# A change to a kernel

A Trainium2 kernel in Tile for eight cores. Each change is traced through the code before it is run; then its result is given, and at the end why.

## The inputs

From the reference program:

~~~python
kernel_name = 'mk_adaln_ffn_d2_seqx_r4_a8d453'
~~~

The reference program's inputs, by name, type and shape, before any split over the cores:

~~~text
x: bfloat16 [16, 256, 256]
cond_1024: bfloat16 [16, 256]
L0_cond_router_W: bfloat16 [512, 8]
L0_cond_router_bias: bfloat16 [8]
L0_cond_w1: bfloat16 [256, 512]
L0_cond_w3: bfloat16 [256, 512]
L0_cond_w2: bfloat16 [512, 256]
L0_cond_W1e: bfloat16 [8, 256, 256]
L0_cond_W2e: bfloat16 [8, 256, 256]
L0_ffn_gamma: bfloat16 [256]
L0_ffn_beta: bfloat16 [256]
L0_ffn_w_q: bfloat16 [2048, 256]
L0_ffn_keys: bfloat16 [8, 64, 2, 128]
L0_ffn_key_in: bfloat16 [4096, 256]
L0_ffn_key_out: bfloat16 [4096, 256]
L1_cond_Wx: bfloat16 [256, 1024]
L1_cond_Wh: bfloat16 [256, 1024]
L1_cond_b: bfloat16 [1024]
L1_ffn_ln1_g: bfloat16 [256]
L1_ffn_ln1_b: bfloat16 [256]
L1_ffn_w_qkv: bfloat16 [256, 768]
L1_ffn_b_qkv: bfloat16 [768]
L1_ffn_w_o: bfloat16 [256, 256]
L1_ffn_b_o: bfloat16 [256]
L1_ffn_ln2_g: bfloat16 [256]
L1_ffn_ln2_b: bfloat16 [256]
L1_ffn_gate_w: bfloat16 [256, 8]
L1_ffn_gate_b: bfloat16 [8]
L1_ffn_W1: bfloat16 [8, 256, 1024]
L1_ffn_b1: bfloat16 [8, 1024]
L1_ffn_W2: bfloat16 [8, 1024, 256]
L1_ffn_b2: bfloat16 [8, 256]
~~~

## The kernel

This version passes the check below. Parts that the changes do not touch are left out, as marked.

~~~python
import concourse.bass as bass
import concourse.tile as tile
from concourse import mybir
from concourse.masks import make_identity
A = mybir.ActivationFunctionType
O = mybir.AluOpType
dt = mybir.dt
AX = mybir.AxisListType
F32, F16, BF = dt.float32, dt.float16, dt.bfloat16
RSQRT2 = 0.7071067811865476
def input_shard_spec():
    ax = ("core_a", "core_b", "hbm")
    return {"x": (ax, None, None), "cond_1024": (ax, None)}
def kernel(tc, ins, outs, dbg=None):
    nc = tc.nc
    out = outs[0]
    P = 128
    mm = nc.tensor.matmul
    V, S, G = nc.vector, nc.scalar, nc.gpsimd
    from contextlib import ExitStack
    es = ExitStack()
    with es:
        cp = es.enter_context(tc.sbuf_pool(name="const", bufs=1))
# ... lines 24 to 44 left out
        def load(name, src, shape, eng=None, pat=None, reg=None, **kw):
# ... lines 46 to 77 left out
        wh = load("wh", "L1_cond_Wh", [P, 2, 1024], pat="(k p) n -> p k n", p=P)
# ... lines 79 to 95 left out
        V.tensor_copy(out=idh[:], in_=idb[:])
# ... lines 97 to 102 left out
        V.tensor_copy(out=iota8[:], in_=io[:, 0:8])
        iota1 = cp.tile([P, 64], F16, name="iota1")
        V.tensor_copy(out=iota1[:], in_=io[:])
# ... lines 106 to 108 left out
        V.tensor_copy(out=selb[:], in_=idh[0:8, 0:8].unsqueeze(2).broadcast_to([8, 8, P]))
# ... lines 110 to 119 left out
        V.tensor_copy(out=cnd[:], in_=cps0[:].rearrange("p (s k) -> p k s", s=2))
        condB = cp.tile([P, 2, P], BF, name="condB")
        V.tensor_copy(out=condB[:].rearrange("p k (s t) -> p k s t", s=2),
                      in_=cnd[:].unsqueeze(3).broadcast_to([P, 2, 2, 64]))
# ... lines 124 to 151 left out
        V.tensor_tensor(out=rsel[:], in0=rs[:], in1=rbias[:].unsqueeze(1).broadcast_to([P, 4, 8]), op=O.add)
# ... lines 153 to 156 left out
        V.tensor_tensor(out=msk[:], in0=rsel[:], in1=rmx[:, :, 1:2].broadcast_to([P, 4, 8]), op=O.is_ge)
        rg = w1p.tile([P, 4, 8], F32, name="rg")
        V.tensor_tensor(out=rg[:], in0=rs[:], in1=msk[:], op=O.mult)
        den = w1p.tile([P, 4], F32, name="den")
        V.tensor_reduce(out=den[:], in_=rg[:], op=O.add, axis=AX.X)
        flag = w1p.tile([P, 4], F32, name="flag")
        V.tensor_scalar(out=flag[:], in0=den[:], scalar1=1e-9, scalar2=None, op0=O.is_gt)
        rcp = w1p.tile([P, 4], F32, name="rcp")
        V.tensor_scalar(out=rcp[:], in0=den[:], scalar1=1e-9, scalar2=None, op0=O.add)
        V.reciprocal(out=rcp[:], in_=rcp[:])
        V.tensor_tensor(out=rcp[:], in0=rcp[:], in1=flag[:], op=O.mult)
        V.tensor_scalar(out=flag[:], in0=flag[:], scalar1=-0.5, scalar2=0.5, op0=O.mult, op1=O.add)
        V.tensor_tensor(out=rg[:], in0=rg[:], in1=rcp[:].unsqueeze(2).broadcast_to([P, 4, 8]), op=O.mult)
        V.tensor_tensor(out=msk[:], in0=msk[:], in1=flag[:].unsqueeze(2).broadcast_to([P, 4, 8]), op=O.mult)
        comb = w1p.tile([P, 4, 8], F16, name="comb")
        V.tensor_tensor(out=comb[:], in0=rg[:], in1=msk[:], op=O.add)
        vecT = cp.tile([P, 80], F32, name="vecT")
# ... lines 174 to 202 left out
        V.tensor_copy(out=vecT[:], in_=vps[:])
# ... lines 204 to 224 left out
        def m_part(q):
            for kt in range(2):
                mp = big("mp", [P, 8, 64])
                for h in range(8):
                    mm(mp[:, h, :], lhsT=wq[:, q * 8 + h, 128 * kt:128 * kt + 128],
                       rhs=kyT[:, h, :].rearrange("p (k q) -> p q k", q=2)[:, q, :], start=True, stop=True)
                S.activation(M[:, kt, 512 * q:512 * q + 512], mp[:].rearrange("p a b -> p (a b)"), A.Copy)
        xc = cp.tile([P, 2, 512], F16, name="xc")
# ... lines 233 to 236 left out
        V.tensor_scalar(out=gam3[:], in0=vecT[:, 4:6], scalar1=1.0 / 3.0, scalar2=None, op0=O.mult)
        for m in range(2):
            y = big("yc")
            for k in range(4):
                mm(y[:], lhsT=w2[:, k, 128 * m:128 * m + 128], rhs=hsh[:, k, :], start=(k == 0), stop=False)
            for k in range(16):
                mm(y[:], lhsT=w2e[:, k, 128 * m:128 * m + 128], rhs=hex_[:, k, :], start=False, stop=(k == 15))
            V.bn_stats(out=st[:, m, :], in_=y[:])
            V.bn_aggr(out=mv[:, m, :], in_=st[:, m, :])
            S.activation(xcf[:, m, :], y[:], A.Copy)
            S.activation(xc[:, m, :], y[:], A.Copy, scale=1.0 / 3.0)
# ... lines 248 to 251 left out
        V.tensor_copy(out=mvs[:], in_=mv[:].rearrange("p a b -> p (a b)"))
# ... lines 253 to 259 left out
        def t1mm(c, g, n):
            gp = big("gp", [P, n, P])
            for j in range(n):
                l = n * g + j
                for k in range(2):
                    mm(gp[:, j, :], lhsT=kinT[:, k, 128 * l:128 * l + 128], rhs=xc[:, k, 128 * c:128 * c + 128], start=(k == 0), stop=(k == 1))
            return gp
        def t1tile(c, g0, g1):
            for g in range(g0, g1):
                S.activation(t1all[:, 4 * g:4 * g + 4, 128 * c:128 * c + 128], t1mm(c, g, 4)[:], A.Gelu)
        def t1_ops(ops, c):
            for g in range(16):
# ... lines 272 to 276 left out
                ops("PE", 430, f, [], [key])
                ops("ACT", 270, lambda K=K, er=er: S.activation(er[:], K["t"][:], A.Erf, scale=RSQRT2), [key], ["er%d" % (g % 2)])
                ops("DVE", 335, lambda K=K, er=er, g=g: V.scalar_tensor_tensor(out=t1all[:, 2 * g:2 * g + 2, 128 * c:128 * c + 128], in0=er[:], scalar=1.0, in1=K["t"][:], op0=O.add, op1=O.mult),
                    ["er%d" % (g % 2), key], ["t1%d.%d" % (c, g)])
        ms.__exit__(None, None, None)
        with tc.collective(replica_groups=[list(range(8))], shared_outs=[allmv[:]], sems=1) as cc:
            (recv,) = cc.sems
            cc.remote_dma_broadcast_einops(allmv[:], mvs[:], remote_sem=recv, repeat="R p f -> S p R f")
            cc.wait_inc(recv, 16, acquire=[allmv[:]])
        ms = tc.manual_schedule(engines={E_.PE, E_.Activation, E_.DVE, E_.Pool})
        ms.__enter__()
        mu = w1p.tile([P, 4], F32, name="mu")
        V.tensor_reduce(out=mu[:], in_=allmv[:].rearrange("p r f -> p f r"), op=O.add, axis=AX.X)
        dm = w1p.tile([P, 8, 4], F32, name="dm")
        V.scalar_tensor_tensor(out=dm[:], in0=allmv[:], scalar=8.0, in1=mu[:].unsqueeze(1).broadcast_to([P, 8, 4]), op0=O.mult, op1=O.subtract)
        V.tensor_tensor(out=dm[:], in0=dm[:], in1=dm[:], op=O.mult)
        vm = w1p.tile([P, 4], F32, name="vm")
        V.tensor_reduce(out=vm[:], in_=dm[:].rearrange("p r f -> p f r"), op=O.add, axis=AX.X)
        var = w1p.tile([P, 2], F32, name="var")
        V.scalar_tensor_tensor(out=var[:], in0=vm[:, 0:4:2], scalar=1.0 / 64.0, in1=mu[:, 1:4:2], op0=O.mult, op1=O.add)
        V.tensor_scalar(out=var[:], in0=var[:], scalar1=0.125 / 9.0, scalar2=1e-5, op0=O.mult, op1=O.add)
        bsc = w1p.tile([P, 2], F32, name="bsc")
        G.tensor_tensor(out=bsc[:], in0=var[:], in1=eps[:, 0:2], op=O.pow)
        V.tensor_tensor(out=bsc[:], in0=bsc[:], in1=gam3[:], op=O.mult)
        bof = w1p.tile([P, 2], F32, name="bof")
        V.tensor_tensor(out=bof[:], in0=mu[:, 0:4:2], in1=bsc[:], op=O.mult)
        V.scalar_tensor_tensor(out=bof[:], in0=bof[:], scalar=-0.125, in1=vecT[:, 6:8], op0=O.mult, op1=O.add)
        def xnpart(c0, c1, e_):
            for m in range(2):
                e_.tensor_scalar(out=xn[:, m, c0:c1], in0=xcf[:, m, c0:c1], scalar1=bsc[:, m:m + 1], scalar2=bof[:, m:m + 1], op0=O.mult, op1=O.add)
# ... lines 307 to 309 left out
        x1T = cp.tile([P, 2, 512], F16, name="x1T")
        xW = cp.tile([P, 4, 8, P], F16, name="xW")
        gm = [0, 1, 2, 3, 4, 5, 6, 7]
        assert R1[0] <= 65536 - 4608 - 512 and R2[0] <= mark and R2b[0] <= mark + 32768, (R1, R2, mark, R2b)
# ... lines 314 to 318 left out
        class Ops:
            def __init__(self):
                self.l = []
            def __call__(self, eng, cost, fn, r=(), w=(), nb=-1):
                self.l.append([eng, cost, fn, tuple(r), tuple(w), nb])
            def run(self, a=0, b=None):
                for o_ in self.l[a:b]:
                    o_[2]()
        nhead = {}
        def peer_ops(c, parts):
            ops = Ops()
# ... lines 330 to 349 left out
            for q in range(2):
                for k in range(2):
                    def f(q=q, k=k):
                        if k == 0:
                            alloc("sp.%d" % q)
                        mm(K["sp.%d" % q][:], lhsT=xn[:, k, cs], rhs=M[:, k, 512 * q:512 * q + 512], start=(k == 0), stop=(k == 1))
                    ops("PE", 430, f, [], [u + "ps.sp%d" % q])
            for q in range(2):
                for h in range(8):
                    ops("DVE", 133, lambda q=q, h=h: V.max(out=sv[:, q, h, :], in_=K["sp.%d" % q][:, 64 * h:64 * h + 64]),
                        [u + "ps.sp%d" % q], ["sv%d%d" % (q, h)])
                for h in range(8):
                    ops("DVE", 137, lambda q=q, h=h: V.max_index(out=si[:, q, h, :], in_max=sv[:, q, h, :], in_values=K["sp.%d" % q][:, 64 * h:64 * h + 64]),
                        [u + "ps.sp%d" % q, "sv%d%d" % (q, h)], ["si%d%d" % (q, h)])
            for g in range(4):
                hs = slice(2 * g, 2 * g + 2)
                ops("DVE", 202, lambda hs=hs: V.tensor_tensor(out=gr[:, hs], in0=sv[:, 0, hs].unsqueeze(3).broadcast_to([P, 2, 8, 8]),
                                                              in1=sv[:, 1, hs].unsqueeze(2).broadcast_to([P, 2, 8, 8]), op=O.add),
                    ["sv%d%d" % (q, h) for q in range(2) for h in range(2 * g, 2 * g + 2)], ["gr%d" % g])
            for h in range(8):
                ops("DVE", 133, lambda h=h: V.max(out=tv[:, h, :], in_=grf[:, h, :]), ["gr%d" % (h // 2)], ["tv%d" % h])
            for h in range(8):
                ops("DVE", 137, lambda h=h: V.max_index(out=ti[:, h, :], in_max=tv[:, h, :], in_values=grf[:, h, :]),
                    ["gr%d" % (h // 2), "tv%d" % h], ["ti%d" % h])
# ... lines 374 to 376 left out
            ops("DVE", 140, lambda: V.tensor_tensor(out=td[:], in0=tv[:], in1=tv[:, :, 0:1].broadcast_to([P, 8, 8]), op=O.subtract), tvs, ["td"])
            ops("DVE", 100, lambda: V.tensor_scalar(out=ab[:, 0, :], in0=tif, scalar1=3, scalar2=None, op0=O.logical_shift_right), tis, ["ab0"])
            ops("DVE", 100, lambda: V.tensor_scalar(out=ab[:, 1, :], in0=tif, scalar1=7, scalar2=None, op0=O.bitwise_and), tis, ["ab1"])
            ops("ACT", 150, lambda: S.activation(e0[:], td[:], A.Tanh, scale=0.5), ["td"], ["e0"])
            nhead["th"] = len(ops.l)
            ops("DVE", 190, lambda: V.tensor_copy(out=sif[:], in_=si[:]), ["si%d%d" % (q, h) for q in range(2) for h in range(8)], ["sif"])
            for q in range(2):
                for g in range(4):
                    ops("DVE", 202, lambda q=q, g=g: V.tensor_tensor(
                        out=oh[:, q, 2 * g:2 * g + 2].rearrange("p h j a -> p (h j) a"),
                        in0=ab[:, q, 16 * g:16 * g + 16].unsqueeze(2).broadcast_to([P, 16, 8]),
                        in1=iota8[:].unsqueeze(1).broadcast_to([P, 16, 8]), op=O.is_equal), ["ab%d" % q], ["oh%d%d" % (q, g)])
            for q in range(2):
                for g in range(4):
                    ops("Pool", 330, lambda q=q, g=g: G.tensor_tensor(
                        out=oh[:, q, 2 * g:2 * g + 2], in0=oh[:, q, 2 * g:2 * g + 2],
                        in1=sif[:, q, 2 * g:2 * g + 2].unsqueeze(2).broadcast_to([P, 2, 8, 8]), op=O.mult),
                        ["sif", "oh%d%d" % (q, g)], ["oh%d%d" % (q, g)])
            ops("DVE", 105, lambda: V.tensor_scalar(out=e1[:], in0=e0[:], scalar1=-1.0, scalar2=1.0, op0=O.mult, op1=O.add), ["e0"], ["e1"])
            for g in range(2):
                ops("DVE", 270, lambda g=g: V.reciprocal(out=e1[:, 4 * g:4 * g + 4], in_=e1[:, 4 * g:4 * g + 4]), ["e1"], ["e1r%d" % g])
            ops("DVE", 135, lambda: V.scalar_tensor_tensor(out=e0[:], in0=e0[:], scalar=1.0, in1=e1[:], op0=O.add, op1=O.mult), ["e0", "e1", "e1r0", "e1r1"], ["e0"])
            ops("DVE", 130, lambda: V.tensor_reduce(out=zz[:], in_=e0[:], op=O.add, axis=AX.X), ["e0"], ["zz"])
            ops("DVE", 125, lambda: V.reciprocal(out=zz[:], in_=zz[:]), ["zz"], ["zz"])
            ops("DVE", 135, lambda: V.scalar_tensor_tensor(out=pk[:, 2, :].rearrange("p (h j) -> p h j", h=8), in0=e0[:], scalar=1.0 if c < 2 else 0.5,
                                                           in1=zz[:].unsqueeze(2).broadcast_to([P, 8, 8]), op0=O.mult, op1=O.mult), ["e0", "zz"], ["pk2"])
# ... lines 403 to 407 left out
                    ops("DVE", 202, lambda q=q, g=g: red(q, g), ["oh%d%d" % (q, g)], ["pk%d%d" % (q, g)])
            nhead["pp"] = len(ops.l)
            for s in range(2):
                ss = slice(64 * s, 64 * s + 64)
                def f(s=s, ss=ss):
                    alloc("pp.%d" % s, [P, 3, 64])
                    for j in range(3):
                        mm(K["pp.%d" % s][ss, j, :], lhsT=pk[ss, j, :], rhs=idh[ss, ss], start=True, stop=True)
                ops("PE", 320, f, ["pk%d%d" % (q, g) for q in range(2) for g in range(4)] + ["pk2"], [u + "ps.pp%d" % s])
                ops("DVE", 260, lambda s=s, ss=ss: V.tensor_copy(out=pT[ss], in_=K["pp.%d" % s][ss]), [u + "ps.pp%d" % s], ["pT%d" % s])
            out_ops = [ops]
            for pi, (a, b) in enumerate(parts):
                ops = Ops()
                out_ops.append(ops)
# ... lines 422 to 429 left out
        def peer_part(ops, c, pi, a, b, pT, K):
# ... lines 431 to 436 left out
            for q in range(a // 16, b // 16):
                qs = slice(16 * q, 16 * q + 16)
                for r in range(4):
                    rs_ = slice(16 * r, 16 * r + 16)
                    yk = "Y%d.%d" % (q, r)
                    ops("DVE", 202, lambda qs=qs, rs_=rs_: V.tensor_tensor(out=Y[:, rs_, qs], in0=iota3[:, rs_, qs], in1=pT[:, 1, qs].unsqueeze(1).broadcast_to([P, 16, 16]),
                                                                           op=O.is_equal), ["pT0", "pT1"], [yk])
                    we, wn, wc = (G, "Pool", 620) if r % 2 and c else (V, "DVE", 202)
                    ops(wn, wc, lambda qs=qs, rs_=rs_, we=we: we.tensor_tensor(out=Y[:, rs_, qs], in0=Y[:, rs_, qs], in1=pT[:, 2, qs].unsqueeze(1).broadcast_to([P, 16, 16]),
                                                                               op=O.mult), ["pT0", "pT1", yk], [yk])
                for g2 in range(8 * q, 8 * q + 8):
                    g2s = slice(2 * g2, 2 * g2 + 2)
                    ops("DVE", 202, lambda g2s=g2s: V.tensor_tensor(out=X[:, g2s], in0=iota1[:].unsqueeze(1).broadcast_to([P, 2, 64]),
                                                                    in1=pT[:, 0, g2s].unsqueeze(2).broadcast_to([P, 2, 64]), op=O.is_equal),
                        ["pT0", "pT1"], ["X%d" % g2])
            for g in range(a // 16, b // 16):
                for s in range(2):
                    ss = slice(64 * s, 64 * s + 64)
                    key = "wp.%d%d" % (s, g)
                    for q in range(4):
                        def f(s=s, g=g, q=q, ss=ss, key=key):
                            if q == 0:
                                alloc(key, [P, 16, 32])
                            for t in range(4 * q, 4 * q + 4):
                                tt = 16 * g + t
                                for hf in range(2):
                                    mm(K[u + key][64 * hf:64 * hf + 64, t, :], lhsT=X[ss, tt, :], rhs=Y[ss, 32 * hf:32 * hf + 32, tt],
                                       start=True, stop=True, skip_group_check=True)
                        tq = 4 * g + q
                        ops("PE", 220, f, ["X%d" % (2 * tq), "X%d" % (2 * tq + 1), *["Y%d.%d" % (g, r) for r in range(4)]], [u + "ps." + key])
                    for q in range(2):
                        ops("ACT", 270, lambda s=s, g=g, q=q, key=key: S.activation(
                            Wd[:, :, 64 * s + 16 * g + 8 * q:64 * s + 16 * g + 8 * q + 8].rearrange("p l t -> p t l"), K[u + key][:, 8 * q:8 * q + 8], A.Copy),
# ... lines 470 to 472 left out
            for g in range(32 // nl):
                gl = slice(nl * g, nl * g + nl)
                for s in range(2):
                    ops("DVE", 135, lambda gl=gl, s=s: V.tensor_tensor(out=Hv[:, gl, s, ts], in0=t1v[:, gl, c, s, ts], in1=Wv[:, gl, s, ts], op=O.mult),
                        wds + (["t1%d.%d" % (c, g2) for g2 in range(nl * g // 2, (nl * g + nl + 1) // 2)] if c > 1 else []), ["H%d.%s.%d" % (l, q, s) for l in range(nl * g, nl * g + nl) for q in blk])
            for m in range(2):
                for g in range(32 // nl):
                    def f(m=m, g=g):
                        if m == 0 and g == 0:
                            alloc("up.0", [P, 2, 2, n])
                        for l in range(nl * g, nl * g + nl):
                            mm(K[u + "up.0"][:, m], lhsT=kout[:, l, 128 * m:128 * m + 128], rhs=Hv[:, l, :, ts], start=(l == 0), stop=(l == 31))
                    ops("PE", 215, f, ["H%d.%s.%d" % (l, q, s) for l in range(nl * g, nl * g + nl) for q in blk for s in range(2)], [u + "ps.up"])
            for m in range(2):
                ops("DVE", 80 + 2 * n, lambda m=m: V.tensor_tensor(out=x1v[:, m, c, :, ts], in0=K[u + "up.0"][:, m], in1=xTv[:, m, c, :, ts], op=O.add),
                    [u + "ps.up"], ["x1T%d%d.%d" % (c, m, pi)])
            for hf in range(2):
                key = "xp.%d" % hf
                def f(hf=hf, key=key):
                    alloc(key, [P, 4, 2, n])
                    mm(K[u + key][:].rearrange("p j s t -> p j (s t)"), lhsT=lb[:, hf], rhs=idb[0:4, 0:4].unsqueeze(2).broadcast_to([4, 4, 2 * n]), start=True, stop=False, skip_group_check=True)
                ops("PE", 7 * n + 110, f, ["x1T%d0.%d" % (c, pi), "x1T%d1.%d" % (c, pi)], [u + "ps." + key])
                for j in range(4):
                    def f(hf=hf, j=j, key=key):
                        m = gm[4 * hf + j]
                        for k in range(2):
                            mm(K[u + key][:, j], lhsT=wx[:, k, 128 * m:128 * m + 128], rhs=x1v[:, k, c, :, ts], start=False, stop=(k == 1 and j == 3), skip_group_check=True)
                    ops("PE", (54 if n < 64 else 107) * 2 + 4, f, ["x1T%d0.%d" % (c, pi), "x1T%d1.%d" % (c, pi)], [u + "ps." + key])
                for q in range(2):
                    ops("ACT", 60 + 4 * n, lambda hf=hf, q=q, key=key: S.activation(xWv[:, c, 4 * hf + 2 * q:4 * hf + 2 * q + 2, :, ts].rearrange("p m s t -> p (m s) t"),
# ... lines 503 to 518 stand in the diff
                    i = self.n
                    self.n += 1
                    self.eng[i] = eng
                    deps = set()
                    for k in r:
                        if k in self.lastw:
                            deps.add(self.lastw[k])
                        self.readers.setdefault(k, []).append(i)
                    for k in w:
                        if k in self.lastw:
                            deps.add(self.lastw[k])
                        deps.update(self.readers.get(k, ()))
                        self.lastw[k] = i
                        self.readers[k] = []
                    deps.discard(i)
                    ps = [k for k in (*r, *w) if "ps." in k]
                    for k in ps:
                        self.users[k] = self.users.get(k, 0) + 1
                    self.q.append((i, eng, cost, fn, deps, nb, ps, self.grp, deadline))
            def ready(self, d, eng):
                if d not in self.done:
                    return 1e18
                return self.done[d] + (self.SAME if self.eng[d] == eng else self.LAT)[self.eng[d]]
            def run_free(self, hooks):
                free = dict(PE=0.0, ACT=0.0, DVE=0.0, Pool=0.0)
                keyof = {i: k for k, i in self.lastw.items()}
                while self.q:
                    best, seen, first = None, set(), self.q[0][7]
                    for idx, (i, eng, cost, fn, deps, nb, ps, grp, dl) in enumerate(self.q[:700]):
                        if any(d not in self.done for d in deps):
                            continue
                        st = max([free[eng]] + [self.ready(d, eng) for d in deps])
                        if best is not None and st >= best[0]:
                            continue
                        if any(k not in self.free_at for k in ps):
                            lim = self.maxps - (0 if grp == first else 1)
                            held = sorted(v for v in self.free_at.values() if v > st)
                            if len(held) >= lim:
                                if held[len(held) - lim] >= 1e17:
                                    continue
                                st = held[len(held) - lim]
                                if best is not None and st >= best[0]:
                                    continue
                        best = (st, idx)
                    st, idx = best
                    i, eng, cost, fn, deps, nb, ps, grp, dl = self.q.pop(idx)
                    fn()
                    free[eng] = self.done[i] = st + cost
                    for k in ps:
                        self.users[k] -= 1
# ... lines 569 to 574 stand in the diff
                cur, end = base + a, base + b
                if eng == "Pool":
                    cur = max(cur, self.pool_t)
                moved = True
                while moved and self.q:
                    moved = False
                    first = max(self.q[0][7], 2)
                    for idx, (i, e, cost, fn, deps, nb, ps, grp, dl) in enumerate(self.q[:400]):
                        if e != eng or nb > t or cur + cost > end and not (eng == "Pool" and cur < end):
                            continue
                        st = max([cur] + [self.ready(d, eng) for d in deps])
                        if st > cur + 130 or st + cost > end and eng != "Pool":
                            continue
                        new = [k for k in ps if k not in self.free_at]
                        if new:
                            live = sum(1 for v in self.free_at.values() if v > cur)
                            if live >= self.maxps - (0 if grp == first else 1):
                                continue
                        fn()
                        cur = st + cost
                        self.done[i] = cur
                        for k in ps:
                            self.users[k] -= 1
                            self.free_at[k] = 1e18 if self.users[k] else self.done[i] + self.LAT[eng]
                        del self.q[idx]
                        moved = True
                        break
                if eng == "Pool":
# ... lines 603 to 644 stand in the diff
            it.fill(t, "A1")
            it.fill(t, "G1")
            it.fill(t + 1, "D1") if t < 255 else None
        RK = [kin_off + 2048]
        kT = at(RK, [P, 4, 512], F16, "kT")
        qT = at(RK, [P, 4, 512], F16, "qT")
        nTa = at(RK, [P, 2, 512], F16, "nTa")
        vp = at(RK, [P, 4, 16, 17], F16, "vp")
        assert RK[0] <= kin_off + 16384
        wkq = cp.tile([P, 2, 2, 16, 32], F16, name="wkq")
        wv = cp.tile([P, 2, 256], F16, name="wv")
        bpad = cp.tile([1, 2, 16, 32], F16, name="bpad")
        bvr = cp.tile([1, 256], F16, name="bvr")
        biasT = cp.tile([P, 8], F32, name="biasT")
        mxp = cp.tile([P, 4, 4, 16], F32, name="mxp")
        mxk = cp.tile([P, 4, 16], F32, name="mxk")
        Ex = [cp.tile([P, 16, 32], F16, name="Ex%d" % i) for i in range(2)]
        l1b = cp.tile([P, 2], BF, name="l1b")
        V.tensor_copy(out=l1b[:], in_=vecT[:, 10:12])
        onesh = cp.tile([1, P], F16, name="onesh")
# ... lines 665 to 668 left out
        def l1init_ops(ops):
            K = {}
            t1k = ["t1%d.%d" % (c, g) for c in (2, 3) for g in range(16)]
            ops("Pool", 300, lambda: G.memset(vp[:, :, :, 16:17], 1.0), t1k, ["vp0"], nb=65)
            for i in range(2):
                ops("Pool", 600, lambda i=i: G.memset(Ex[i][:], 0.0), [], ["Ex%d" % i], nb=65)
            ops("Pool", 1740, lambda: G.memset(wkq[:], 0.0), [], ["wkq"], nb=40)
            ops("Pool", 200, lambda: G.memset(bpad[:], 0.0), [], ["bpad"], nb=40)
            ops("Pool", 100, lambda: G.memset(bpad[:, 1, :, 16:17], 1.0), ["bpad"], ["bpad1"])
            for k in range(2):
                g_ = vecT[:, 8 + k:9 + k]
                hd = lambda a: a.rearrange("p (h d) -> p h d", h=16)
                ops("Pool", 800, lambda k=k, g_=g_: G.tensor_scalar(out=wkq[:, k, 0, :, 0:16], in0=hd(wqkv[:, k, 0:256]), scalar1=g_, scalar2=0.25, op0=O.mult, op1=O.mult), ["wkq"], ["wq%d" % k])
                ops("Pool", 800, lambda k=k, g_=g_: G.tensor_scalar(out=wkq[:, k, 1, :, 0:16], in0=hd(wqkv[:, k, 256:512]), scalar1=g_, scalar2=None, op0=O.mult), ["wkq"], ["wk%d" % k])
                ops("Pool", 800, lambda k=k, g_=g_: G.tensor_scalar(out=wv[:, k, :], in0=wqkv[:, k, 512:768], scalar1=g_, scalar2=None, op0=O.mult), [], ["wv%d" % k], nb=40)
            for j in range(3):
                js = slice(256 * j, 256 * j + 256)
                def f(j=j, js=js):
                    K[j] = big("bp", [1, 256])
                    for k in range(2):
                        mm(K[j][:], lhsT=l1b[:, k:k + 1], rhs=wqkv[:, k, js], start=(k == 0), stop=(k == 1))
                ops("PE", 430, f, [], ["ps.bp%d" % j], nb=44)
                if j < 2:
                    ops("DVE", 335, lambda j=j, js=js: V.tensor_tensor(out=bpad[:, j, :, 0:16], in0=K[j][:].rearrange("p (h d) -> p h d", h=16),
                                                                       in1=bqkv[:, js].rearrange("p (h d) -> p h d", h=16), op=O.add), ["ps.bp%d" % j, "bpad", "bpad1"], ["brow%d" % j])
                else:
                    ops("DVE", 335, lambda j=j, js=js: V.tensor_tensor(out=bvr[:], in0=K[j][:], in1=bqkv[:, js], op=O.add), ["ps.bp%d" % j], ["brow2"])
            ops("Pool", 700, lambda: G.tensor_scalar(out=bpad[:, 0], in0=bpad[:, 0], scalar1=0.25, scalar2=None, op0=O.mult), ["brow0"], ["brow0"])
            def f():
                K["b"] = big("bT", [P, 8])
                for j in range(2):
                    for b in range(4):
                        mm(K["b"][:, 4 * j + b:4 * j + b + 1], lhsT=bpad[:, j, 4 * b:4 * b + 4, :].rearrange("p h d -> p (h d)"), rhs=onesh[:, 0:1], start=True, stop=True)
            ops("PE", 300, f, ["brow0", "brow1"], ["ps.bT"])
            ops("DVE", 90, lambda: V.tensor_copy(out=biasT[:], in_=K["b"][:]), ["ps.bT"], ["biasT"])
        def ln_stats(ops, u, src, pskey, sfx):
# ... lines 705 to 711 left out
            ops("Pool", 340, lambda: G.tensor_tensor(out=rr[:], in0=ve[:], in1=eps[:, 0:1], op=O.pow), ["ve" + sfx], ["rr" + sfx])
            return mv2, rr
        def l1pre_ops(ops, c):
            nb = 64 * c + 65
# ... lines 716 to 718 left out
            for s in range(2):
                def f(s=s):
                    if s == 0:
                        K["h"] = big("hps", [P, 2, P])
                    for k in range(2):
                        mm(K["h"][64 * s:64 * s + 64, k, :], lhsT=HT[:, 1 + 64 * c:65 + 64 * c, k, s], rhs=idh[:], start=True, stop=True, skip_group_check=True)
                ops("PE", 240, f, [], [u + "ps.h"], nb=nb)
            hp_ = lambda: K["h"][:].rearrange("p k t -> p (k t)")
            mv2, rr = ln_stats(ops, u, hp_, u + "ps.h", "")
            ops("DVE", 455, lambda: V.tensor_scalar(out=n[:], in0=hp_(), scalar1=mv2[:, 0:1], scalar2=rr[:], op0=O.subtract, op1=O.mult),
# ... lines 729 to 733 left out
            ops("PE", 215, f2, ["ln"], [u + "ps.n"])
            ops("ACT", 270, lambda: S.activation(nTv[:, :, :, c], K["n"][:].rearrange("p k (s t) -> p k s t", s=2), A.Copy), [u + "ps.n", "vp0"], ["nT%d" % c])
            for j, nm, dst in ((1, "k", kTv), (0, "q", qTv)):
                for hb in range(2):
                    def f3(j=j, nm=nm, hb=hb):
                        if hb == 0:
                            K[nm] = big("l" + nm, [P, 4, 2, 64])
                        for b in range(2 * hb, 2 * hb + 2):
                            for k in range(2):
                                mm(K[nm][:, b], lhsT=wkq[:, k, j, 4 * b:4 * b + 4, :].rearrange("p h d -> p (h d)"), rhs=nTv[:, k, :, c], start=(k == 0), stop=(k == 1))
                    ops("PE", 430, f3, ["nT%d" % c, "wq0", "wq1", "wk0", "wk1"], [u + "ps." + nm])
                for b in range(4):
                    ops("ACT", 251, lambda j=j, nm=nm, b=b, dst=dst: S.activation(dst[:, b, :, c], K[nm][:, b], A.Identity, bias=biasT[:, 4 * j + b:4 * j + b + 1]),
                        [u + "ps." + nm, "biasT"], ["%sT%d_%d" % (nm, c, b)])
        def v_ops(ops, s, kp):
# ... lines 749 to 751 left out
            for k in range(2):
                def f(k=k):
                    if k == 0:
                        K["v"] = big("lv", [P, 256])
                    mm(K["v"][:], lhsT=nTa[:, k, cs], rhs=wv[:, k, :], start=(k == 0), stop=False)
                    if k == 1:
                        mm(K["v"][:], lhsT=onesh[:], rhs=bvr[:], start=False, stop=True)
                ops("PE", 215 if k == 0 else 540, f, ["nT%d" % (2 * kp), "nT%d" % (2 * kp + 1), "wv0", "wv1", "brow2"], [u + "ps.v"])
            ops("ACT", 270, lambda: S.activation(vp[:, 2 * s + kp, :, 0:16], K["v"][:].rearrange("p (h d) -> p h d", h=16), A.Copy), [u + "ps.v", "vp0"], ["v%d%d" % (s, kp)])
        def qk_keys(nm, c):
            return ["%sT%d_%d" % (nm, c, b) for b in range(4)]
        def maxblock_ops(ops, qc, kc, cost=215):
            for r in range(4):
# ... lines 765 to 767 left out
                for g in range(2):
                    def f(r=r, hs=hs, K=K, g=g):
                        if g == 0:
                            K["t"] = big("sp2", [P, 4, 64])
                        for b in range(2 * g, 2 * g + 2):
                            for s in range(2):
                                mm(K["t"][64 * s:64 * s + 64, b, :], lhsT=qTv[hs, b, s, qc, :], rhs=kTv[hs, b, s, kc, :], start=True, stop=True,
                                   skip_group_check=True, tile_position=(32 * r, 64 * s))
                    ops("PE", cost, f, qk_keys("q", qc) + qk_keys("k", kc), [key])
# ... lines 777 to 779 left out
        def maxlast_ops(ops):
            for r in range(4):
                hs = slice(32 * r, 32 * r + 32)
                for g in range(2):
                    K = {}
                    key = "ps.ml%d%d" % (r, g)
                    def f(hs=hs, K=K, g=g, r=r):
                        K["t"] = big("sp2", [P, 2, 256])
                        for b in range(2):
                            for s in range(2):
                                mm(K["t"][64 * s:64 * s + 64, b, :], lhsT=qTv[hs, 2 * g + b, s, 3, :], rhs=kT[hs, 2 * g + b, 256 * s:256 * s + 256], start=True, stop=True,
                                   skip_group_check=True, tile_position=(32 * r, 64 * s))
                    ops("PE", 430, f, qk_keys("q", 3) + [k for c in range(4) for k in qk_keys("k", c)], [key])
                    ops("DVE", 610, lambda r=r, K=K, g=g: V.tensor_reduce(out=mxk[:, 3, r + 8 * g:r + 8 * g + 5:4], in_=K["t"][:], op=O.max, axis=AX.X), [key], ["mxk3.%d%d" % (r, g)])
        def maxfinish_ops(ops, qc):
# ... lines 795 to 800 left out
            ops("DVE", 80, lambda: V.tensor_scalar(out=e[:, :, 16], in0=mxk[:, qc, :], scalar1=-1.0, scalar2=None, op0=O.mult),
                ["mxk%d" % qc] + ["mxk3.%d%d" % (r, g) for r in range(4) for g in range(2)] * (qc == 3), [ek])
            def f():
                K["t"] = big("qm", [P, 4, 2, 64])
                for b in range(4):
                    mm(K["t"][:, b], lhsT=idh[:], rhs=qTv[:, b, :, qc], start=True, stop=False)
                    mm(K["t"][:, b].rearrange("p s t -> p (s t)"), lhsT=e[:, 4 * b:4 * b + 4, :].rearrange("p h d -> p (h d)"), rhs=idh[:], start=False, stop=True)
            ops("PE", 600, f, [ek] + qk_keys("q", qc), ["ps.qm%d" % qc])
            for g in range(2):
                ops("ACT", 270, lambda g=g: S.activation(qTv[:, 2 * g:2 * g + 2, :, qc], K["t"][:, 2 * g:2 * g + 2], A.Copy), ["ps.qm%d" % qc], qk_keys("q", qc)[2 * g:2 * g + 2] + ["qm%d.%d" % (qc, g)])
        xnpart0()
        HALF = [(0, 32), (32, 64)]
        PARTS = [(0, 16), (16, 32), (32, 64)]
        o0 = peer_ops(0, PARTS)
        nsp = 4
        nth = nhead["th"]
        o0[0].run(0, nsp)
        t1tile(0, 0, 8)
        o0[0].run(nsp, nth)
        t1tile(1, 0, 4)
        npp = nhead["pp"]
# ... lines 822 to 828 stand in the diff
        p_ = Ops()
        p_.l, o0[2].l = pre, [o for o in o0[2].l if o not in pre]
        o0[1].run(0, nh)
        p_.run(0, 10)
        o0[1].run(nh, na)
        p_.run(10, 16)
        o0[1].run(na)
        p_.run(16)
        it = Inter()
        o1 = peer_ops(1, HALF)
# ... lines 839 to 850 stand in the diff
            it.add(hd, 64 * c)
# ... lines 852 to 860 stand in the diff
            for j in range(c + 1):
                maxblock_ops(o_, c, j)
            for j in range(c):
                maxblock_ops(o_, j, c)
            if c == 1:
                for s in range(2):
                    v_ops(o_, s, 0)
# ... lines 868 to 874 stand in the diff
                mw1 = load(name="mw1", src="L1_ffn_W1", reg=RM, shape=[P, 16, 1024], pat="e (k p) n -> p (e k) n", p=P)
            if t == 192:
                mw2 = load(name="mw2", src="L1_ffn_W2", reg=RM2, shape=[P, 64, 256], pat="e (k p) n -> p (e k) n", p=P)
            lstm_step(t, it)
        for o in it.q:
            o[3]()
        RT = [0]
        h2T = at(RT, [P, 2, 512], F16, "h2T")
        xa = at(RT, [P, 4, 256], F32, "xa")
        hids = [at(RT, [P, 8, 256], F16, "hid%d" % i) for i in range(2)]
        Pt = [at(RT, [P, 2, 2, 4, 512], F16, "Pt0"), at([65536 + 16384], [P, 2, 2, 4, 512], F16, "Pt1")]
        assert RT[0] <= 32768 and 65536 + 32768 <= kin_off + 2048
        every = at([65536], [P, 2, 8, 512], BF, "every")
        ew = w1p.tile([P, 4, 8], F32, name="ew")
        ewT = w1p.tile([8, 512], F16, name="ewT")
        ob = [w1p.tile([P, 512], BF, name="ob%d" % i) for i in range(2)]
        def attend_ops(ops, qh):
            for s in range(2):
                for kp in range(2):
                    for r in range(4):
# ... lines 895 to 897 left out
                        def f(K=K, s=s, kp=kp, r=r, hs=hs):
                            K["t"] = big("sp3", [P, 4, P])
                            for b in range(4):
                                mm(K["t"][:, b, :], lhsT=kT[hs, b, 256 * s + 128 * kp:256 * s + 128 * kp + 128],
                                   rhs=qT[hs, b, 256 * s + 128 * qh:256 * s + 128 * qh + 128], start=True, stop=True, skip_group_check=True, tile_position=(32 * r, 0))
                        ops("PE", 260, f, ["qm%d.%d" % (c, g) for c in (2 * qh, 2 * qh + 1) for g in range(2)] + [k for c in range(4) for k in qk_keys("k", c)], [key])
                        ops("ACT", 478, lambda K=K, s=s, kp=kp, r=r: S.activation(Pt[qh][:, s, kp, r, :], K["t"][:].rearrange("p a b -> p (a b)"), A.Exp), [key], ["P%d%d%d%d" % (qh, s, kp, r)])
                tile_ops(ops, qh, s)
        def tile_ops(ops, qh, s):
# ... lines 907 to 917 left out
            for g in range(4):
                def f(g=g):
                    if g == 0:
                        K["o"] = big("op", [P, 16, 17])
                    for h in range(4 * g, 4 * g + 4):
                        for kp in range(2):
                            mm(K["o"][:, h, :], lhsT=Pt[qh][:, s, kp, h % 4, 128 * (h // 4):128 * (h // 4) + 128], rhs=vp[:, 2 * s + kp, h, :],
                               start=(kp == 0), stop=(kp == 1), skip_group_check=True)
                ops("PE", 220, f, ["P%s%d%d" % (x, kp, r) for kp in range(2) for r in range(4)] + ["v%d%d" % (s, kp) for kp in range(2)], ["ps.o" + x])
            ops("DVE", 150, lambda: V.reciprocal(out=rz, in_=K["o"][:, :, 16]), ["ps.o" + x], ["sm" + z])
            ops("DVE", 335, lambda: V.tensor_tensor(out=on[:], in0=K["o"][:, :, 0:16], in1=rz.unsqueeze(2).broadcast_to([P, 16, 16]), op=O.mult), ["ps.o" + x, "sm" + z], ["on" + z])
# ... lines 929 to 932 left out
            ops("PE", 130, f, ["on" + z], ["ps.ot" + x])
            ops("DVE", 150, lambda: V.tensor_copy(out=onT[:], in_=K["ot"][:]), ["ps.ot" + x], ["onT" + z])
            def f():
                K["a"] = big("attn", [P, 256])
                mm(K["a"][:], lhsT=onesb[:], rhs=bo[:], start=True, stop=False, skip_group_check=True)
                for k in range(2):
                    mm(K["a"][:, 128 * k:128 * k + 128], lhsT=HT[:, 1 + 128 * qh:129 + 128 * qh, k, s], rhs=idh[:], start=False, stop=False, skip_group_check=True)
                for k in range(2):
                    mm(K["a"][:], lhsT=onT[:, k, :], rhs=wo[:, k, :], start=False, stop=(k == 1), skip_group_check=True)
            ops("PE", 700, f, ["onT" + z], ["ps.a" + x])
            mv2, rr = ln_stats(ops, x, lambda: K["a"][:], "ps.a" + x, "t" + z)
            ops("DVE", 455, lambda: V.tensor_scalar(out=n2[:], in0=K["a"][:], scalar1=mv2[:, 0:1], scalar2=rr[:], op0=O.subtract, op1=O.mult),
                ["ps.a" + x, "mv2t" + z, "rrt" + z], ["n2" + z])
            ops("ACT", 270, lambda: S.activation(xa[:, i, :], K["a"][:], A.Copy), ["ps.a" + x], ["xa%d" % i])
# ... lines 947 to 950 left out
            ops("PE", 130, f, ["n2" + z], ["ps.n" + x])
            for k in range(2):
                ops("DVE", 252, lambda k=k: V.tensor_scalar(out=h2T[:, k, hc_], in0=K["n"][:, k, :], scalar1=vecT[:, 12 + k:13 + k], scalar2=vecT[:, 14 + k:15 + k],
                                                            op0=O.mult, op1=O.add), ["ps.n" + x], ["h2%d.%d" % (i, k)])
            def f():
                K["g"] = big("lg", [P, 8])
                for k in range(2):
                    mm(K["g"][:], lhsT=h2T[:, k, hc_], rhs=gw[:, k, :], start=(k == 0), stop=False)
                mm(K["g"][:], lhsT=onesb[:], rhs=gb[:], start=False, stop=True)
            ops("PE", 80, f, ["h2%d.%d" % (i, k) for k in range(2)], ["ps.g" + x])
# ... lines 961 to 963 left out
            ops("ACT", 60, lambda: S.activation(gd, gd, A.Exp), ["gd" + z], ["gd" + z])
            ops("DVE", 75, lambda: V.tensor_tensor(out=gk, in0=gk, in1=gd, op=O.mult), ["gk" + z, "gd" + z], ["gk" + z])
            ops("DVE", 75, lambda: V.tensor_reduce(out=gs, in_=gk, op=O.add, axis=AX.X), ["gk" + z], ["gs" + z])
            ops("DVE", 75, lambda: V.reciprocal(out=gs, in_=gs), ["gs" + z], ["gs" + z])
            ops("DVE", 75, lambda: V.tensor_scalar(out=ew[:, i, :], in0=gk, scalar1=gs, scalar2=None, op0=O.mult), ["gk" + z, "gs" + z], ["ew%d" % i])
# ... lines 969 to 972 left out
            ops("PE", 60, f, ["ewh" + z], ["ps.e" + x])
            ops("DVE", 130, lambda: V.tensor_copy(out=ewT[:, 128 * i:128 * i + 128], in_=K["e"][:]), ["ps.e" + x], ["ewT%d" % i])
            def f():
                K["b"] = big("bb", [P, 256])
                mm(K["b"][:], lhsT=ewT[:, 128 * i:128 * i + 128], rhs=b2[:], start=True, stop=False, skip_group_check=True)
                for k in range(2):
                    mm(K["b"][:, 128 * k:128 * k + 128], lhsT=x1T[:, k, 256 * s + 128 * qh:256 * s + 128 * qh + 128], rhs=idh[:], start=False, stop=True, skip_group_check=True)
            ops("PE", 270, f, ["ewT%d" % i], ["ps.b" + x])
            ops("DVE", 335, lambda: V.tensor_tensor(out=xa[:, i, :], in0=xa[:, i, :], in1=K["b"][:], op=O.add), ["ps.b" + x, "xa%d" % i], ["xa%d" % i])
        def moe_ops(ops, qh):
            cols = slice(256 * qh, 256 * qh + 256)
            def expert_in(e):
                hid, hk = hids[e % 2], "hid%d." % (e % 2)
                for f2 in range(4):
                    K = {}
                    key = "ps.h%d%d%d" % (qh, e, f2)
                    def f(K=K, f2=f2):
                        K["t"] = big("hp2", [P, 2, 256])
                        for j in range(2):
                            ff = 2 * f2 + j
                            for k in range(2):
                                mm(K["t"][:, j, :], lhsT=mw1[:, 2 * e + k, 128 * ff:128 * ff + 128], rhs=h2T[:, k, cols], start=(k == 0), stop=(k == 1))
                    ops("PE", 525, f, ["h2%d.%d" % (2 * qh + s, k) for s in range(2) for k in range(2)], [key])
                    for j in range(2):
                        ff = 2 * f2 + j
                        bcol = vecT[:, 16 + 8 * e + ff:17 + 8 * e + ff]
                        if j == 0 or f2 == 3:
                            ops("ACT", 358, lambda K=K, j=j, ff=ff, bcol=bcol: S.activation(hid[:, ff, :], K["t"][:, j, :], A.Relu, bias=bcol), [key], [hk + "%d" % ff])
# ... lines 1001 to 1003 left out
            def expert_out(e):
                hid, hk = hids[e % 2], "hid%d." % (e % 2)
                for s in range(2):
# ... lines 1007 to 1009 left out
                    for g in range(2):
                        def f(K=K, s=s, g=g):
                            if g == 0:
                                K["t"] = big("yo", [P, 256])
                            for ff in range(4 * g, 4 * g + 4):
                                mm(K["t"][:], lhsT=hid[:, ff, 128 * s:128 * s + 128], rhs=mw2[:, 8 * e + ff, :], start=(ff == 0), stop=(ff == 7))
                        ops("PE", 525, f, [hk + "%d" % ff for ff in range(4 * g, 4 * g + 4)], [key])
                    ops("DVE", 398, lambda K=K, i=i: V.scalar_tensor_tensor(out=xa[:, i, :], in0=K["t"][:], scalar=ew[:, i, e:e + 1], in1=xa[:, i, :], op0=O.mult, op1=O.add),
                        [key, "xa%d" % i, "ew%d" % i], ["xa%d" % i])
            expert_in(0)
            for e in range(8):
                if e < 7:
                    expert_in(e + 1)
                expert_out(e)
            for s in range(2):
                i = 2 * qh + s
                ops("DVE", 200, lambda i=i, s=s: V.tensor_copy(out=ob[qh][:, 256 * s:256 * s + 256], in_=xa[:, i, :]), ["xa%d" % i] + ["ob%d" % (i - 1)] * s, ["ob%d" % i])
        def send(qh):
            with tc.collective(replica_groups=[list(range(8))], shared_outs=[every[:, qh]], sems=1) as cc:
                (recv,) = cc.sems
                cc.remote_dma_broadcast_einops(every[:, qh], ob[qh][:], remote_sem=recv, repeat="R p f -> S p R f")
                cc.wait_inc(recv, 16, acquire=[every[:, qh]])
# ... lines 1032 to 1038 stand in the diff
        l1pre_ops(g0, 3)
        for j in range(2):
            maxblock_ops(g0, j, 3)
            maxfinish_ops(g0, j)
        for s in range(2):
            v_ops(g0, s, 1)
        attend_ops(g1, 0)
        maxblock_ops(g2, 2, 3)
        maxfinish_ops(g2, 2)
        maxlast_ops(g2)
        maxfinish_ops(g2, 3)
        attend_ops(g3, 1)
        moe_ops(g4, 0)
        for g_ in (g0, g1, g2, g3, g4):
            it.add(g_)
        g5 = Ops()
        moe_ops(g5, 1)
        it.add(g5)
        it.run_free({"ob1": lambda: send(0)})
        ms.__exit__(None, None, None)
        send(1)
~~~

## The check

Each version is built for the chip and then run in the instruction-level simulator with its race detector on. The run must end, and the outputs must be finite and agree with the reference within bounds. A version can fail by a data race, a semaphore race, a deadlock, NaN or inf, wrong values, a read of memory that it has not written, or a refusal by the build. The simulator fills memory that was never written with NaN and refuses most reads of bytes that still belong to an earlier tile. Tile gives a tile its slot at its first write; tiles of one tag take their slots in the order in which the code first writes them, while other ready work may be reordered; a deadlock over slots is found when the kernel is built. The race detector takes semaphore waits and drains, with what follows from them, as order. Queue order serves between TensorE's matmuls and transposes, except in the row-tile case below; on another engine it does not order a compute instruction's write after an earlier compute instruction's read, whatever the distance. It also counts as data races, when nothing orders them, two engines on one PSUM bank and 32-partition quadrant, reads included; two matmuls from different row tiles of one tiling mode into one bank and quadrant; and two Pool instructions in which different Q7 cores both read or both write the same 16 partitions, the cores being counted from each operand's start partition. A wait on an engine's compute instruction covers its earlier compute instructions. Most reads of SBUF or PSUM bytes last written under another tensor's name are refused, padding included.

## Change 1, to the kernel above

~~~diff
--- before.py
+++ after.py
@@ -503,16 +503,15 @@
                                                                             K[u + key][:, 2 * q:2 * q + 2].rearrange("p m s t -> p (m s) t"), A.Copy),
                         [u + "ps." + key], ["xW%d.%d.%d%d" % (c, pi, hf, q)])
         class Inter:
-            STEP = 1380.0
+            STEP = 1362.0
             LAT = dict(PE=230.0, ACT=220.0, DVE=210.0, Pool=260.0)
             SAME = dict(PE=0.0, ACT=150.0, DVE=125.0, Pool=150.0)
-            WIN = dict(D1=("DVE", -130, 480), D2=("DVE", 840, 1165), A2=("ACT", 556, 880), A1=("ACT", 1045, 1650), P0=("PE", 324, 550),
-                       P1=("PE", 700, 1235), G1=("Pool", 0, 1380))
+            WIN = dict(D1=("DVE", -130, 460), D2=("DVE", 880, 1145), A2=("ACT", 660, 930), A1=("ACT", 1010, 1635), P1=("PE", 432, 1200), G1=("Pool", 0, 1362))
             def __init__(self):
                 self.q, self.lastw, self.readers, self.done, self.free_at = [], {}, {}, {}, {}
                 self.users, self.n, self.grp, self.eng = {}, 0, 0, {}
                 self.pool_t = 0.0
-                self.maxps = 4
+                self.maxps = 3
             def add(self, ops, deadline=None):
                 self.grp += 1
                 for eng, cost, fn, r, w, nb in ops.l:
@@ -569,6 +568,16 @@
                         self.free_at[k] = 1e18 if self.users[k] else st + cost + self.LAT[eng]
                     if keyof.get(i) in hooks:
                         hooks[keyof[i]]()
+            def force(self, t):
+                for o in [o for o in self.q if o[8] is not None and o[8] <= t]:
+                    i, eng, cost, fn, deps, nb, ps, grp, dl = o
+                    assert all(d in self.done for d in deps) and all(k in self.free_at for k in ps), "late"
+                    fn()
+                    self.done[i] = t * self.STEP
+                    for k in ps:
+                        self.users[k] -= 1
+                        self.free_at[k] = 1e18 if self.users[k] else self.done[i] + self.LAT[eng]
+                    self.q.remove(o)
             def fill(self, t, win):
                 eng, a, b = self.WIN[win]
                 base = t * self.STEP
@@ -603,42 +612,42 @@
                     self.pool_t = cur
         HT = cp.tile([P, 257, 2, 2], F16, name="HT")
         DB = [cp.tile([P, 8], F32, name="DB%d" % i) for i in range(2)]
-        sF = [cp.tile([P, 4], F32, name="sF%d" % i) for i in range(2)]
+        CS = [cp.tile([P, 8], F32, name="CS%d" % i) for i in range(2)]
         sO = [cp.tile([P, 4], F32, name="sO%d" % i) for i in range(2)]
         LP = {}
         def lstm_init():
             V.tensor_copy(out=HT[:, 0], in_=cnd[:])
-            for n in ("pFO", "pI", "pG", "pC"):
+            for n in ("pF", "pI", "pG", "pO", "pC"):
                 LP[n] = big(n)
             V.memset(LP["pI"][:, 8:24], 0.0)
-            V.memset(LP["pC"][:, 0:16], 0.0)
+            V.memset(CS[1][:], 0.0)
         def lstm_step(t, it):
             c, tt = t // 64, t % 64
             b = t % 2
             xv = xW[:, c].rearrange("p m (s t) -> p m s t", s=2)[:, :, :, tt]
-            pFO, pI, pG, pC = [LP[n] for n in ("pFO", "pI", "pG", "pC")]
+            pF, pI, pG, pO, pC = [LP[n] for n in ("pF", "pI", "pG", "pO", "pC")]
             DA = pI[:, 8 + 8 * b:16 + 8 * b]
-            CC, CO, th = pC[:, 8 * b:8 * b + 8], pC[:, 8 - 8 * b:16 - 8 * b], pC[:, 16 + 4 * b:20 + 4 * b]
-            for ps, j0, n in ((pFO, 2, 4), (pG, 6, 2), (pI, 0, 2)):
+            CC, th, sF = pC[:, 8 * b:8 * b + 8], pC[:, 16 + 4 * b:20 + 4 * b], pC[:, 24 + 4 * b:28 + 4 * b]
+            for ps, j0, n in ((pF, 2, 2), (pG, 6, 2), (pI, 0, 2), (pO, 4, 2)):
                 mm(ps[:, 0:2 * n].rearrange("p (m s) -> p m s", s=2), lhsT=idh[:], rhs=xv[:, j0:j0 + n], start=True, stop=False, skip_group_check=True)
-            def gate(ps, j0, col):
+            def gate(ps, j0):
                 for j in range(2):
                     for k in range(2):
                         m = gm[j0 + j]
-                        mm(ps[:, col + 2 * j:col + 2 * j + 2], lhsT=wh[:, k, 128 * m:128 * m + 128], rhs=HT[:, t, k, :], start=False, stop=(k == 1 and j == 1), skip_group_check=True)
-            gate(pFO, 2, 0)
-            S.activation(sF[b][:], pFO[:, 0:4], A.Sigmoid)
-            V.tensor_tensor(out=DB[b][:, 1:8:2], in0=CO[:, 1:8:2], in1=sF[b][:], op=O.mult)
-            gate(pG, 6, 0)
+                        mm(ps[:, 2 * j:2 * j + 2], lhsT=wh[:, k, 128 * m:128 * m + 128], rhs=HT[:, t, k, :], start=False, stop=(k == 1 and j == 1), skip_group_check=True)
+            gate(pF, 2)
+            S.activation(sF, pF[:, 0:4], A.Sigmoid)
+            V.tensor_tensor(out=DB[b][:, 1:8:2], in0=CS[1 - b][:, 1:8:2], in1=sF, op=O.mult)
+            gate(pG, 6)
             S.activation(DB[b][:, 0:8:2], pG[:, 0:4], A.Tanh)
-            gate(pI, 0, 0)
+            gate(pI, 0)
             S.activation(DA[:, 1:8:2], pI[:, 0:4], A.Sigmoid)
-            it.fill(t, "P0")
-            gate(pFO, 4, 4)
+            gate(pO, 4)
+            S.activation(sO[b][:], pO[:, 0:4], A.Sigmoid)
             it.fill(t, "A2")
-            S.activation(sO[b][:], pFO[:, 4:8], A.Sigmoid)
             V.tensor_tensor_scan(out=CC, data0=DA, data1=DB[b][:], initial=0.0, op0=O.mult, op1=O.add)
             S.activation(th, CC[:, 1:8:2], A.Tanh)
+            V.tensor_tensor_scan(out=CS[b][:], data0=DA, data1=DB[b][:], initial=0.0, op0=O.mult, op1=O.add)
             it.fill(t, "D2")
             V.tensor_tensor(out=HT[:, t + 1].rearrange("p k s -> p (k s)"), in0=th, in1=sO[b][:], op=O.mult)
             it.fill(t, "P1")
@@ -822,7 +831,7 @@
         o0[0].run(nth, npp)
         o0[0].run(npp)
         t1tile(1, 4, 8)
-        S.activation(sF[0][:], vecT[:, 0:4], A.Sigmoid)
+        S.activation(sO[0][:], vecT[:, 0:4], A.Sigmoid)
         lstm_init()
         pre, nh = [o for o in o0[2].l if o[0] == "DVE"][:16], next(i for i, o in enumerate(o0[1].l) if o[4][0].startswith("H"))
         na = next(i for i, o in enumerate(o0[1].l) if o[4][0].startswith("x1T"))
@@ -839,12 +848,16 @@
         sims = Ops()
         sims.l, o1[0].l = o1[0].l[:nsp], o1[0].l[nsp:]
         it.add(o0[2], 16)
+        it.add(o0[3], 32)
         it.add(sims, 64)
-        it.add(o0[3], 32)
         it.add(o1[0], 64)
         it.add(o1[1], 64)
         it.add(o1[2], 96)
         for c in range(2, 4):
+            if c == 3:
+                o_ = Ops()
+                l1init_ops(o_)
+                it.add(o_, 182)
             o_ = Ops()
             t1_ops(o_, c)
             hd, p0_, p1_ = peer_ops(c, HALF)
@@ -852,9 +865,6 @@
             it.add(o_, 64 * c)
             it.add(p0_, 64 * c)
             it.add(p1_, 64 * c + 32)
-        o_ = Ops()
-        l1init_ops(o_)
-        it.add(o_, 182)
         for c in range(3):
             o_ = Ops()
             l1pre_ops(o_, c)
@@ -868,7 +878,7 @@
             it.add(o_, 256)
         RM2 = [mark]
         for t in range(256):
-            assert not any(o[8] is not None and o[8] <= t for o in it.q), ("late", t)
+            it.force(t)
             if t == 182:
                 assert all(it.lastw[k] in it.done for k in ("wq0", "wq1", "wk0", "wk1", "wv0", "wv1", "brow0", "brow1", "brow2"))
                 RM = [32768]
@@ -1032,7 +1042,7 @@
             for r in range(8):
                 (nc.scalar if qh and r % 2 else nc.sync).dma_start(out=out[2 * r:2 * r + 2, 128 * qh:128 * qh + 128, :].rearrange("s t d -> t s d"),
                                                                    in_=every[:, qh, r].rearrange("p (s d) -> p s d", s=2))
-        S.activation(sF[0][:], sF[0][:], A.Exp, scale=0.0)
+        S.activation(sO[0][:], sO[0][:], A.Exp, scale=0.0)
         it = Inter()
         it.maxps = 8
         g0, g1, g2, g3, g4 = [Ops() for _ in range(5)]
~~~

### Trace

1. Hunks in order.
- `Inter` constants: `STEP` 1380 to 1362, new windows, `P0` gone, `maxps` 4 to 3.
- New `force(t)` issues deadline ops at step t, with an assert "late".
- LSTM: the `sF` SBUF tiles go and `CS[0..1]` [P,8] F32 arrive. `pFO` splits into `pF` and `pO`, making five `big` tiles. `sF` now lives in `pC[:, 24+4b:28+4b]`, and a second scan writes `CS[b]`.
- The table-warming activations target `sO[0]`.
- Queue order: `o0[3]` comes before `sims`. `l1init_ops` moves from after the loop over c to the start of its c == 3 trip, before `t1_ops(o_, 3)`.
- The assert in the t loop becomes `it.force(t)`.

2. Banks. Before: 4 persistent tiles plus `maxps` 4, total 8. After: 5 plus 3, total 8. The budget agrees with 8 PSUM banks.

3. LSTM arithmetic. Is the cell state right?
- t=0, b=0: `V.memset(CS[1][:], 0.0)` precedes the read of `CS[1 - b][:, 1:8:2]`, which is `CS[1]`. DB odd columns = 0·f, DB even columns = tanh g.
- DA is `pI[:, 8:16]`, even columns 0 from the memset of 8:24, odd columns sigmoid i. The scan gives g on even columns and i·g + f·c on odd ones. The same scan fills `CS[0]`.
- t=1, b=1 reads `CS[0]`, writes `CS[1]`, and uses DA 16:24.
- t=255, b=1 reads `CS[0]`, written at t=254.
The dropped memset of `pC[:, 0:16]` is harmless, since CC, th and sF are each written before their reads. This closes.

4. Operand rules.
- `V.tensor_tensor(... in0=CS[1 - b] ..., in1=sF)` has one PSUM input.
- Both scans take DA from PSUM and DB from SBUF.
- The HT product takes th from PSUM and `sO` from SBUF.
The Trainium skill's PSUM page allows VectorE at most one PSUM tensor input, and every case has one. The PSUM writes are F32 if `big` defaults to F32; its definition is left out.

5. Accumulation bits. `pF` and `pO` now have separate banks, each with a `start=True` seed and then `start=False` gates on columns 0:4. The start in `pI` clears bits and not data, so DA's zeros in 8:24 survive. The seeds use j0 2, 6, 0, 4 with n=2, matching `gate(pF, 2)`, `gate(pG, 6)`, `gate(pI, 0)`, `gate(pO, 4)`. Closed.

6. `pC` shared by ACT (sF, th) and DVE (CC). Could the two engines meet in the bank? Tile serializes same-bank accesses of two engines within one tensor, and the accesses alternate: sF, DB read, scan, th, HT product. The second scan touches `pI` and `CS`, not `pC`. WAR on `CS[b]`: step t-1 read it on DVE and step t writes it; Tile tracks this. Closed.

7. Windows. A2 is 660 to 930 = 270, which exactly holds a 270 ACT op. A1 is 625. P1 is 768 against the former 226 + 535 = 761. D1 is 590 and D2 265. Does "late" fire? The fill loop depends on many costs in omitted lines, so it cannot be settled. Throughput looks sufficient: PE work for a chunk is about 26 µs against 64 × 768 ns = 49 µs.

8. `o0[3]` before `sims`: `sims` holds only the four "sp" PE ops, whose keys carry the prefix u. No data key is shared with `o0[3]`. The group numbers shift, which alters only slot limits.

9. The move of `l1init_ops`. Its first op is `G.memset(vp[:, :, :, 16:17], 1.0), t1k, ["vp0"], nb=65`, with `t1k` = "t12.g" and "t13.g" for g 0..15. What does that protect? `RK = [kin_off + 2048]` and `assert RK[0] <= kin_off + 16384` put kT, qT, nTa and vp in a region named for `kin`. `t1mm` reads `kinT[:, k, 128 * l:...]` for l to 31 and k to 1. That is 2 × 4096 two-byte elements = 16384 bytes, the size in the assert. The line that allocates `kinT` is left out, but name and size agree.
Offsets: kT 2048..6144, qT 6144..10240, nTa 10240..12288, vp 12288..14464 (4·16·17·2 = 2176). The k=1 half of kinT begins at 8192, so vp covers its elements 2048..3135, l = 16..24. Those are read by `t1_ops` g = 8..12, at two l per g.

10. How does `add` resolve `t1k` now? The loop says `if k in self.lastw: deps.add(...)`. Old order: both chunks' t1 ops had been added, so the memset waited on all 32. New order: at c == 3, `l1init_ops(o_)` and `it.add(o_, 182)` run before `t1_ops(o_, 3)`. "t12.g" resolve. "t13.g" are absent from `lastw`, so no dependency arises. The guard for chunk 3 is lost.

11. Could the chunk 3 t1 ops still go first by luck? `self.readers.setdefault(k, []).append(i)` records the memset as reader of "t13.g". When the DVE op writing "t13.g" is added, `deps.update(self.readers.get(k, ()))` makes it depend on the memset. So every chunk 3 t1 DVE op is issued after the memset. Each t1 matmul group holds its PSUM key until that DVE op, and `maxps` is 3, so at most three groups are issued before the memset. Later groups, g = 8..12 among them, read kinT after the memset has put 1.0 under vp's name at every 17th element. This holds for every outcome of the window filler. `force` keeps the same dependencies.

12. Further damage: the ACT op writing `nTv` waits on "vp0" as its guard, and `kT`/`qT` follow it. With "vp0" early, `l1pre_ops` for c=0 (nb 65) may write nTa, kT and qT over kinT too before chunk 3's t1 is done. Tile's access ordering cannot restore this, since the matmuls are issued later in program order than the overwrites.

13. Table warming: `sO[0]` is fully written at init and again by step 254 before the final Exp with scale 0. Closed.

14. Weighing. The LSTM rewrite holds. The "late" assert is possible but unproven. The moved `l1init_ops` reverses the order of the vp memset and chunk 3's kinT matmuls on every schedule. The first such matmul reads bytes last written under vp (or nTa, kT, qT), which the simulator refuses. Without that refusal the values would be wrong. The forecast is the refused read.

Verdict before the run: it reads memory that it has not written, or goes out of bounds (chance of passing: 6 in 100).

### Result

The version deadlocked.

~~~text
concourse.bass_interp.DeadlockException: Deadlock detected!
Tile mw1_9023 (needed by I-9024, InstDMACopy from kernel.py::51) is waiting for a slot of tag 'offset=32768 bytes=32768 bufs=1 align_bytes=32' of pool 'arena' (bufs=1); live tiles on the bytes of that tag's free slots: bqkv_154, wqkv_152.
Tile mw2_9486 (needed by I-9487, InstDMACopy from kernel.py::51) is waiting for a slot of tag 'offset=112640 bytes=32768 bufs=1 align_bytes=32' of pool 'arena' (bufs=1); live tiles on the bytes of that tag's free slots: Hd_633, Wd_632, X_630, Y_631.
Tile vp_644 (needed by I-5594, InstMemset from kernel.py::681) is waiting for a slot of tag 'offset=108544 bytes=2176 bufs=1 align_bytes=32' of pool 'arena' (bufs=1); live tiles on the bytes of that tag's free slots: kinT_421.
If tiles on the same bytes must be live at the same time, give one of them other bytes, for example with offset= or a larger ring window.
Core 0, ins I-5653, InstTensorTensor from kernel.py::445 deadlocked waiting for instruction I-5594, InstMemset from kernel.py::681 to start in instruction I-5653
Core 0, ins I-5812, InstMatmult from kernel.py::463 deadlocked waiting for instruction I-5653, InstTensorTensor from kernel.py::445 to complete in instruction I-5812
Core 0, ins I-5813, InstMatmult from kernel.py::463 deadlocked waiting for instruction I-5812, InstMatmult from kernel.py::463 to start in instruction I-5813
Core 0, ins I-5814, InstMatmult from kernel.py::463 deadlocked waiting for instruction I-5653, InstTensorTensor from kernel.py::445 to complete in instruction I-5814
Core 0, ins I-5814, InstMatmult from kernel.py::463 deadlocked waiting for instruction I-5812, InstMatmult from kernel.py::463 to start in instruction I-5814
Core 0, ins I-5816, InstMatmult from kernel.py::463 deadlocked waiting for instruction I-5653, InstTensorTen
~~~

## Trying a fix

Steps 10 and 11 found the lost guard. The message gives it as a slot wait: I-5594, vp's memset at offset 108544, waits for kinT_421; I-5653 and the matmuls wait behind it. Within `l1init_ops` only this memset needs "t13.g", so it alone must follow chunk 3's t1 ops.

~~~diff
--- before.py
+++ after.py
@@ -678,6 +678,4 @@
         def l1init_ops(ops):
             K = {}
-            t1k = ["t1%d.%d" % (c, g) for c in (2, 3) for g in range(16)]
-            ops("Pool", 300, lambda: G.memset(vp[:, :, :, 16:17], 1.0), t1k, ["vp0"], nb=65)
             for i in range(2):
                 ops("Pool", 600, lambda i=i: G.memset(Ex[i][:], 0.0), [], ["Ex%d" % i], nb=65)
@@ -868,4 +866,7 @@
         for c in range(3):
             o_ = Ops()
+            if c == 0:
+                t1k = ["t1%d.%d" % (d, g) for d in (2, 3) for g in range(16)]
+                o_("Pool", 300, lambda: G.memset(vp[:, :, :, 16:17], 1.0), t1k, ["vp0"], nb=65)
             l1pre_ops(o_, c)
             for j in range(c + 1):
~~~

The memset is now added after both chunks' t1 ops, so it depends on all 32 keys and is issued after kinT's last matmul; nT, kT and qT follow it through "vp0". Its deadline becomes 256, beyond `force`, and no group number changes. The mw1 and mw2 waits should clear with the blocked queues. Layer 1 work starts later, and the new windows could still leave a forced op late or hide a second fault, but the build already passed step 192. Chance of passing: 77 in 100.

The patched version passed the check.

The patched version passes, so the moved memset was the whole fault that the check could see. It was not run on a chip. The patch cures the fault by restoring the 32 keys. It gives up only the memset's earlier place and its deadline of 182. In "it alone must follow chunk 3's t1 ops", "alone" holds within `l1init_ops`; `nTa`, `kT` and `qT` must follow too, through "vp0". No run tested the windows or the LSTM hunk alone.

## Why change 1 failed

Step 10's lost dependency decides the case. A slot is freed only after every accessor of the earlier tile, those later in code order included, so `vp`'s first write waits for chunk 3's `kinT` reads. The message shows the order holding: I-5653, the multiplication into `Y` of line 445, which goes to Pool for odd r when c is not 0, waits for the memset to start, and matmuls wait for I-5653. That chunk 3's `kinT` reads stand behind such work is inferred from step 11, since the printed message breaks off before naming one.

Before the change `l1init_ops` stood after the loop over c, with all 32 keys in `lastw`.

On a chip. The build stops while the instructions are being ordered, so no program exists and nothing reaches a chip.

The trace in hindsight. Steps 9 to 11 found the lost dependency and the inverted order, and their offsets recount: `vp` at 12288 from `kin_off`, l = 16..24. Step 12 went wrong: "Tile's access ordering cannot restore this, since the matmuls are issued later in program order than the overwrites." Step 11 had likewise let the memset put 1.0 over `kinT`. Both assumed that a first write may proceed while the earlier tile still has accessors to come. The stated rule that a tile gets its slot at its first write should have raised the question of who holds those bytes.

Step 12's early writes of nTa, kT and qT fall for the same reason. So do step 14's refused read and its wrong values, and with them the verdict: the memset never starts, so no `kinT` read can find `vp`'s bytes. Step 7's "about 26 µs" cannot be recounted from the printed lines, as `nl` is left out. Its open question about "late" closes for the patched version, which keeps the assert and passes.

To carry over. When ops that first write a tile over an older tile's bytes are queued earlier, check that every key they wait on is already in `lastw`. If a reader of the older tile stands behind that first write, or behind work that waits for it, on engines kept in issue order, expect a slot deadlock rather than an overwrite.
